# A change to a kernel

A Trainium2 kernel in Tile. Each change is traced through the code before it is run; then its result is given, and at the end why.

## The inputs

The reference program's inputs, by name, type and shape:

~~~text
x: float32 [6250, 160]
src: int32 [200000]
dst: int32 [200000]
edge_attr_10: float32 [200000, 10]
edge_attr_4: float32 [200000, 4]
edge_attr_64: float32 [200000, 64]
node_vec1: float32 [6250, 1]
node_vec1_n2: float32 [6250, 1]
node_vec1_n3: float32 [6250, 1]
L0_gnn_Ws_sc_a: float32 [64, 64]
L0_gnn_Wv_sc_a: float32 [32, 32]
L0_gnn_Ws_sc_c: float32 [64, 64]
L0_gnn_Wv_sc_c: float32 [32, 32]
L0_gnn_Ws_l1_a: float32 [64, 64]
L0_gnn_Wv_l1_a: float32 [32, 32]
L0_gnn_Ws_l1_c: float32 [64, 64]
L0_gnn_Wv_l1_c: float32 [32, 32]
L0_gnn_W_fc1: float32 [10, 100]
L0_gnn_W_fc2: float32 [100, 192]
L0_gnn_Ws_l2_a: float32 [96, 96]
L0_gnn_Wv_l2_a: float32 [96, 96]
L0_gnn_Ws_l2_c: float32 [96, 96]
L0_gnn_Wv_l2_c: float32 [96, 96]
L0_gnn_Ws_l3: float32 [96, 64]
L0_gnn_Wv_l3: float32 [96, 32]
L1_gnn_lin1_ws: float32 [64, 64]
L1_gnn_lin1_wv: float32 [32, 32]
L1_gnn_fc_w1: float32 [64, 64]
L1_gnn_fc_w2: float32 [64, 224]
L1_gnn_sc_ws: float32 [64, 96]
L1_gnn_sc_wv: float32 [32, 32]
L1_gnn_lin2_ws: float32 [96, 96]
L1_gnn_lin2_wv: float32 [128, 32]
~~~

## The kernel

This version passes the check below.

~~~python
import math
from contextlib import ExitStack
import concourse.bass as bass
import concourse.tile as tile
from concourse import mybir
from concourse.masks import make_identity
from concourse._compat import with_exitstack
F32 = mybir.dt.float32
I32 = mybir.dt.int32
AF = mybir.ActivationFunctionType
OP = mybir.AluOpType
AX = mybir.AxisListType
ET = mybir.EngineType
P = 128
N = 6250
E = 200000
S, V = 64, 32
D = S + 3 * V
NB = (N + P - 1) // P
NT = (E + P - 1) // P
W = 32
TMIN, TMAX = 3, 12
NP = NB * P + W
CH = 48
EC = 8
BG = 4
ZERO = 8
ROWS = P * NB + P
EPS = 1e-5
C_S = math.sin(math.pi / 8.0)
C_X = math.cos(math.pi / 8.0)
def plan():
    groups, t = [], 0
    while t < NT:
        n = TMAX
        while n > TMIN:
            u = (t + n) / NT
            if 8 * n * u + u * math.sqrt(P * n) / 4 <= W - 1.4:
                break
            n -= 1
        n = min(n, NT - t)
        groups.append((t, n))
        t += n
    return groups
GROUPS = plan()
NG = len(GROUPS)
def ready():
    after = []
    for b in range(NB - 1):
        u = math.sqrt(P * (b + 1) / N)
        e = E * u + 4.5 * math.sqrt(E * u * (1 - u)) + 64
        after.append(next((g for g, (t, _) in enumerate(GROUPS) if t * P >= e), NG))
    return after + [NG]
READY = ready()
def zeroed(g):
    b = ZERO + 4 + (GROUPS[g][0] + GROUPS[g][1] - 1) // 4
    return NP if b >= NB else b * P
def rows_of(b):
    return min(P, N - b * P)
def edges_of(t):
    return min(P, E - t * P)
@with_exitstack
def kernel_body(ctx: ExitStack, tc: tile.TileContext, a, out):
    nc = tc.nc
    const = ctx.enter_context(tc.tile_pool(name="const", bufs=1))
    prologue = ExitStack()
    pre = prologue.enter_context(tc.tile_pool(name="pre", bufs=1))
    work = prologue.enter_context(tc.tile_pool(name="first", bufs=2))
    psum = ctx.enter_context(tc.tile_pool(name="psum", bufs=2, space=bass.MemoryType.PSUM))
    dram = ctx.enter_context(tc.tile_pool(name="dram", bufs=1, space=bass.MemoryType.DRAM))
    pair = [psum.tile([P, 512], F32, name=f"pair{k}", bufs=1) for k in range(2)]
    tail_n, tail_e = N - (NB - 1) * P, E - (NT - 1) * P
    table = [dram.tile([N, D], F32, name=f"table{i}") for i in range(2)]
    xmid = dram.tile([N, D], F32, name="xmid")
    xown = dram.tile([N, D], F32, name="xown")
    SLOTS = (448, 640)
    acc = [dram.tile([ROWS, SLOTS[i]], F32, name=f"acc{i}") for i in range(2)]
    sm = const.tile([P, 4, NP], F32, name="sm")
    sr = const.tile([P, NP], F32, name="sr")
    def zero(b):
        c = slice(b * P, b * P + P if b < NB - 1 else NP)
        nc.vector.memset(sm[:, :, c], 0.0)
        nc.vector.memset(sr[:, c], 0.0)
    pinned = [True]
    def matmul(*args, **kw):
        r = nc.tensor.matmul(*args, **kw)
        if pinned[0]:
            tc.keep_in_program_order(r)
    def transpose(*args):
        r = nc.tensor.transpose(*args)
        if pinned[0]:
            tc.keep_in_program_order(r)
    chunks = [range(b, min(b + BG, NB - 1)) for b in range(0, NB - 1, BG)] + [range(NB - 1, NB)]
    xs = []
    for bs in chunks:
        x = work.tile([P, BG, D], F32, name="xg", bufs=len(chunks))
        if bs[0] < NB - 1:
            nc.sync.dma_start(x, a["x_main"][:, bs[0]:bs[-1] + 1, :])
        else:
            nc.sync.dma_start(x[:tail_n, 0, :], a["x_tail"])
        xs.append(x)
    first = (const.tile([P, CH, 1], I32, name="src0"), const.tile([P, CH, 4], F32, name="ea0"))
    nc.sync.dma_start(first[0], a["src_main"][:, :CH, :])
    nc.sync.dma_start(first[1], a["ea_main"][:, :CH, :])
    def spread(t, s, v, n, q):
        nc.vector.memset(t, 0.0)
        q.dma_start(t[0:S, 0:n], a[s])
        for k in range(2):
            q.dma_start(t[S + k * V:S + k * V + V, n + k * V:n + k * V + V], a[v])
    l1 = pre.tile([P, 2, P], F32, name="l1")
    l1z = pre.tile([P, 2, V], F32, name="l1z")
    spread(l1[:, 0], "Ws_l1_a", "Wv_l1_a", S, nc.scalar)
    spread(l1[:, 1], "Ws_l1_c", "Wv_l1_c", S, nc.scalar)
    ident = const.tile([P, P], F32, name="ident")
    make_identity(nc, ident)
    for j, (k, q) in enumerate((("a", nc.scalar), ("c", nc.gpsimd))):
        for r in range(0, P, V):
            q.dma_start(l1z[r:r + V, j, :], a[f"Wv_l1_{k}"])
    nv = const.tile([P, NB, 3], F32, name="nv")
    nc.gpsimd.dma_start(nv[:, :NB - 1, :], a["nv_main"])
    nc.gpsimd.dma_start(nv[:tail_n, NB - 1, :], a["nv_tail"])
    fold = const.tile([P, W], F32, name="fold")
    nc.vector.tensor_reduce(fold, ident.rearrange("p (c w) -> p w c", w=W), AX.X, OP.add)
    rest = [const.tile([P, P], F32, name=f"rest{k}") for k in range(3)]
    for t in rest:
        nc.vector.memset(t, 0.0)
    iota = const.tile([P, W], F32, name="iota")
    nc.gpsimd.iota(iota, pattern=[[1, W]], base=0, channel_multiplier=0,
                   allow_small_or_imprecise_dtypes=True)
    d = a["dst"]
    base = const.tile([1, NG], I32, name="base")
    segments, g0 = [], 0
    while g0 < NG:
        g1 = g0
        while g1 < NG and GROUPS[g1][1] == GROUPS[g0][1]:
            g1 += 1
        segments.append((g0, g1))
        g0 = g1
    for g0, g1 in segments:
        t0, n = GROUPS[g0]
        nc.gpsimd.dma_start(base[:, g0:g1], bass.AP(tensor=d.tensor, offset=d.offset + t0 * P,
                                                    ap=[[0, 1], [n * P, g1 - g0]]))
    raw = pre.tile([P, NT], I32, name="raw")
    nc.gpsimd.memset(raw[:, NT - 1:], 0)
    nc.gpsimd.dma_start(raw[:, :NT - 1], a["dst_main"][:, :, 0])
    nc.gpsimd.dma_start(raw[:tail_e, NT - 1:], a["dst_tail"])
    fc1 = [const.tile([P, 100], F32, name="fc1_0"), const.tile([P, P], F32, name="fc1_1")]
    for t in fc1:
        nc.gpsimd.memset(t, 0.0)
    nc.gpsimd.dma_start(fc1[0][0:10], a["W_fc1"])
    fc2 = [const.tile([100, 192], F32, name="fc2_0"), const.tile([P, 224], F32, name="fc2_1")]
    for c0, at, n in ((64, 0, 64), (0, 64, 64), (128, 128, 64)):
        nc.gpsimd.dma_start(fc2[0][:, at:at + n], a["W_fc2"][:, c0:c0 + n])
    w23 = pre.tile([96, 480], F32, name="w23")
    at = 0
    for k, n in (("Ws_l2_a_t", 96), ("Ws_l2_c_t", 96), ("Ws_l3", S),
                 ("Wv_l2_a_t", 96), ("Wv_l2_c_t", 96), ("Wv_l3", V)):
        nc.gpsimd.dma_start(w23[:, at:at + n], a[k])
        at += n
    rm0 = const.tile([96, 4, 2, S + V], F32, name="rm0")
    rr0 = const.tile([64, 2, 2 * V], F32, name="rr0")
    rm1 = const.tile([P, 4, 192], F32, name="rm1")
    rr1 = const.tile([P, 192], F32, name="rr1")
    for t in (rm0, rr0, rm1, rr1):
        nc.gpsimd.memset(t, 0.0)
    limits = pre.tile([1, 2, NG], F32, name="limits")
    nc.gpsimd.memset(limits[:, 0], 0.0)
    for b, g in enumerate(READY):
        if g < NG:
            nc.gpsimd.memset(limits[:, 0, g:min(READY[b + 1], NG)], float(P * (b + 1)))
    g0 = 0
    while g0 < NG:
        g1 = g0
        while g1 < NG and zeroed(g1) == zeroed(g0):
            g1 += 1
        nc.gpsimd.memset(limits[:, 1, g0:g1], float(zeroed(g0) - W))
        g0 = g1
    eps = const.tile([P, 1], F32, name="eps")
    nc.gpsimd.memset(eps, EPS)
    def turn_nodes(bs, x):
        m, n = len(bs), rows_of(bs[0])
        p = psum.tile([P, 512], F32, name="pw", bufs=3)
        for j in range(m):
            transpose(p[:, j * P:j * P + n], x[:n, j, 0:P], ident[:n, :n])
        last = work.tile([P, BG * V], F32, name="xz")
        nc.vector.tensor_copy(last[:n, :m * V].rearrange("p (j d) -> p j d", d=V), x[:n, 0:m, P:D])
        z = pair[0][:, 0:P]
        transpose(z[:m * V, :n], last[:n, :m * V], ident[:n, :n])
        xt = work.tile([P, BG * P], F32, name="xt", bufs=2)
        zt = work.tile([P, P], F32, name="zt", bufs=2)
        w = (m - 1) * P + n
        if (bs[0] // BG) % 2:
            nc.scalar.activation(xt[:, :w], p[:, :w], AF.Copy)
        else:
            nc.vector.tensor_copy(xt[:, :w], p[:, :w])
        nc.scalar.activation(zt[:m * V, :n], z[:m * V, :n], AF.Copy)
        return xt, zt
    def send_nodes(bs, xt, zt):
        n = rows_of(bs[0])
        rows = work.tile([P, BG, D], F32, name="rg", bufs=2)
        qs = []
        for j in range(len(bs)):
            tag, k = (("pg", 2), ("pn", 1), ("pg", 2), (None, 0))[j]
            p = psum.tile([P, 512], F32, name=tag, bufs=k) if tag else pair[1]
            q = p[:n, :2 * D].rearrange("p (w d) -> p w d", w=2)
            matmul(q[:, :, 0:P], xt[:, j * P:j * P + n], l1, start=True, stop=True)
            qs.append(q)
        for j, q in enumerate(qs):
            v = slice(j * V, j * V + V)
            matmul(q[:, :, P:D], zt[v, :n], l1z[v], start=True, stop=True,
                   tile_position=(j * V, 0))
        for j, (b, q) in enumerate(zip(bs, qs)):
            t = rows[:n, j, :]
            nc.scalar.activation(t, q[:, 0, :], AF.Copy, scale=nv[:n, b, 0:1])
            nc.vector.scalar_tensor_tensor(t, q[:, 1, :], nv[:n, b, 1:2], t,
                                           op0=OP.mult, op1=OP.add)
        if n == P:
            nc.sync.dma_start(
                table[0][bs[0] * P:(bs[-1] + 1) * P, :].rearrange("(j p) d -> p j d", p=P),
                rows[:, :len(bs), :])
        else:
            nc.sync.dma_start(table[0][bs[0] * P:N, :], rows[:n, 0, :])
    ones = pre.tile([1, P], F32, name="ones")
    nc.vector.memset(ones, 1.0)
    off = const.tile([P, NT], F32, name="off")
    flag = const.tile([1, 1], I32, name="flag")
    over = pre.tile([P, 1], F32, name="over")
    tops = pre.tile([1, 2], F32, name="tops")
    def check():
        basef = pre.tile([1, NG], F32, name="basef")
        nc.vector.tensor_copy(basef, base)
        nc.vector.tensor_copy(off, raw)
        p = psum.tile([P, 512], F32, name="pw", bufs=3)
        matmul(p[:, :NG], ones, basef, start=True, stop=True)
        for g0, g1 in segments:
            t0, n = GROUPS[g0]
            m = g1 - g0
            o = off[:, t0:t0 + m * n].rearrange("p (g t) -> p g t", t=n)
            nc.vector.tensor_tensor(o, o, p[:, g0:g1, None].to_broadcast([P, m, n]), OP.subtract)
        nc.vector.memset(off[tail_e:, NT - 1:], 0.0)
        ends = pre.tile([P, 2], F32, name="ends")
        nc.vector.tensor_reduce(ends[:, 0:1], off, AX.X, OP.max)
        nc.vector.tensor_reduce(ends[:, 1:2], off, AX.X, OP.min)
        nc.vector.tensor_scalar(ends[:, 0:1], ends[:, 0:1], float(W - 1), None, op0=OP.subtract)
        nc.vector.scalar_tensor_tensor(over, ends[:, 1:2], -1.0, ends[:, 0:1],
                                       op0=OP.mult, op1=OP.max)
        nc.vector.tensor_tensor(limits[:, 0], limits[:, 0], basef, OP.subtract)
        nc.vector.tensor_tensor(limits[:, 1], basef, limits[:, 1], OP.subtract)
        nc.vector.tensor_reduce(tops[:, 1:2], limits, AX.XY, OP.max)
    def checked():
        p = pair[0]
        transpose(p[:1, :P], over, ident)
        nc.vector.tensor_reduce(tops[:, 0:1], p[:1, :P], AX.X, OP.max)
        top = pre.tile([1, 1], F32, name="top")
        nc.vector.tensor_reduce(top, tops, AX.X, OP.max)
        nc.vector.tensor_scalar(flag, top, 0.0, None, op0=OP.is_le)
    previous = None
    for c, (bs, x) in enumerate(zip(chunks, xs)):
        now = bs, turn_nodes(bs, x)
        if previous:
            send_nodes(previous[0], *previous[1])
        previous = now
        if c == 5:
            check()
    send_nodes(previous[0], *previous[1])
    checked()
    r2, r3 = 1.0 / math.sqrt(2.0), 1.0 / math.sqrt(3.0)
    nc.vector.tensor_scalar(fc2[0][:, 160:], fc2[0][:, 160:], r3, None, op0=OP.mult)
    for b in range(ZERO):
        zero(b)
    wsc = [const.tile([P, 2, P], F32, name="wsc"), const.tile([V, 2, V], F32, name="wscz")]
    for j, k in enumerate("ac"):
        spread(wsc[0][:, j], f"Ws_sc_{k}", f"Wv_sc_{k}", S, nc.sync)
        nc.sync.dma_start(wsc[1][:, j], a[f"Wv_sc_{k}"])
    who = [const.tile([P, 288], F32, name="who"), const.tile([V, 2 * V], F32, name="whoz")]
    spread(who[0][:, 0:P], "lin1_ws", "lin1_wv", S, nc.sync)
    spread(who[0][:, P:], "sc_ws", "sc_wv", 96, nc.sync)
    nc.sync.dma_start(who[1][:, 0:V], a["lin1_wv"])
    nc.sync.dma_start(who[1][:, V:], a["sc_wv"])
    r32 = 1.0 / math.sqrt(32.0)
    for o, f in ((who[0][:S], 0.125), (who[0][S:], r32), (who[1], r32)):
        nc.vector.tensor_scalar(o, o, f, None, op0=OP.mult)
    own = const.tile([P, NB, 2], F32, name="own")
    gets = const.tile([P, NB, 2], F32, name="gets")
    half = const.tile([P, NB, 1], F32, name="half")
    for n, bs in ((P, slice(0, NB - 1)), (tail_n, slice(NB - 1, NB))):
        nc.vector.tensor_scalar(own[:n, bs], nv[:n, bs, 0:2], C_S, None, op0=OP.mult)
        nc.vector.tensor_scalar(half[:n, bs], nv[:n, bs, 0:1], 0.5, None, op0=OP.mult)
        m = bs.stop - bs.start
        nc.vector.scalar_tensor_tensor(
            gets[:n, bs], nv[:n, bs, 0:2], C_X / 4.0, nv[:n, bs, 2:3].to_broadcast([n, m, 2]),
            op0=OP.mult, op1=OP.mult)
    p = psum.tile([P, 512], F32, name="pw", bufs=3)
    q = p[:96, :192].rearrange("p (j d) -> p j d", j=2)
    for j in range(2):
        for o, w, m in ((q[:, j, 0:S], w23[:, j * 96:j * 96 + 96], w23[:, 192:256]),
                        (q[:, j, S:], w23[:, 256 + j * 96:352 + j * 96], w23[:, 448:480])):
            matmul(o, w, m, start=True, stop=True)
        for k in range(2):
            matmul(p[k * V:k * V + V, 192 + j * V:224 + j * V],
                   w23[:, 320 + j * 96:352 + j * 96], w23[:, 448:480], start=True, stop=True,
                   tile_position=(0, k * V))
    nc.vector.tensor_copy(rm0[0:64, 0, :, 0:S], q[0:64, :, 0:S])
    nc.vector.tensor_copy(rm0[64:96, 0, :, S:], q[64:96, :, S:])
    for c, at_c, at_d in ((1, (32, 64), 0), (2, (0, 64), 32), (3, (0, 32), 64)):
        for k, r in enumerate(at_c):
            nc.vector.tensor_copy(rm0[r:r + 32, c, :, S:], q[32 * k:32 * k + 32, :, S:])
        nc.vector.tensor_copy(rm0[at_d:at_d + 32, c, :, 0:S], q[64:96, :, 0:S])
    for k in range(2):
        nc.vector.tensor_copy(
            rr0[k * V:k * V + V, :, k * V:k * V + V],
            p[k * V:k * V + V, 192:256].rearrange("p (j d) -> p j d", j=2))
    nc.sync.dma_start(fc1[0][64:74], a["W_fc1"])
    nc.sync.dma_start(fc1[1][:64, :64], a["fc_w1"])
    nc.sync.dma_start(fc1[1][64:, 64:], a["fc_w1"])
    for r in (0, 64):
        for c0, at, n in ((64, 0, 64), (0, 64, 64), (128, 128, 96)):
            nc.sync.dma_start(fc2[1][r:r + 64, at:at + n], a["fc_w2"][:, c0:c0 + n])
    for at, n, f in ((0, 160, 0.125), (160, 32, r3 / 8), (192, 32, r2 / 8)):
        nc.vector.tensor_scalar(fc2[1][:, at:at + n], fc2[1][:, at:at + n], f, None, op0=OP.mult)
    vx, vy, vz = (slice(96 + c * V, 96 + (c + 1) * V) for c in range(3))
    ss = slice(0, 96)
    l2s, l2v = a["lin2_ws"], a["lin2_wv"]
    A0, A1, C0, C1, B, Dd, F = (l2s[0:32], l2s[32:64], l2v[0:32], l2v[32:64], l2v[64:96], l2s[64:96],
                                l2v[96:128])
    rows = (((B, vx), (A0, ss), (B, vy), (A1, ss), (B, vz)),
            ((C0, vx), (F, vz), (C1, vx), (Dd, ss), (F, vy)),
            ((F, vz), (C0, vy), (C1, vy), (F, vx), (Dd, ss)),
            ((F, vy), (Dd, ss), (C0, vz), (F, vx), (C1, vz)))
    pieces = []
    for c, parts in enumerate(rows):
        pieces += [(rm1[32 * k:32 * k + 32, c, v], w) for k, (w, v) in enumerate(parts[:4])]
        pieces.append((rr1[32 * c:32 * c + 32, parts[4][1]], parts[4][0]))
    for o, i in pieces:
        nc.sync.dma_start(o, i)
    fs, fv = 0.25 / math.sqrt(96.0), 0.25 / math.sqrt(128.0)
    for o, f in ((rm1[:, :, 0:96], fs), (rm1[:, :, 96:], fv), (rr1[:, 0:96], fs),
                 (rr1[:, 96:], fv), (rm1[32:64, 1, vz], -1.0), (rm1[96:128, 2, vx], -1.0),
                 (rm1[0:32, 3, vy], -1.0)):
        nc.vector.tensor_scalar(o, o, f, None, op0=OP.mult)
    prologue.close()
    def turned(x, work, tag, bufs):
        n = x.shape[0]
        p = psum.tile([P, 512], F32, name=tag, bufs=bufs)
        transpose(p[:, 0:n], x[:, 0:P], ident[:n, :n])
        transpose(p[:V, P:P + n], x[:, P:D], ident[:n, :n])
        xt = work.tile([P, 2, P], F32, name="xt")
        nc.scalar.activation(xt[:, 0, :n], p[:, 0:n], AF.Copy)
        nc.scalar.activation(xt[:V, 1, :n], p[:V, P:P + n], AF.Copy)
        return xt
    def mixed(xt, n, w, tag, bufs):
        p = psum.tile([P, 512], F32, name=tag, bufs=bufs)
        q = p[:n, :2 * D].rearrange("p (w d) -> p w d", w=2)
        matmul(q[:, :, 0:P], xt[:, 0, :n], w[0], start=True, stop=True)
        matmul(q[:, :, P:D], xt[:V, 1, :n], w[1], start=True, stop=True)
        return q
    def normed(y, mv):
        n = y.shape[0]
        nc.vector.bn_stats(mv[:n, 2:8], y)
        nc.vector.bn_aggr(mv[:n, 0:2], mv[:n, 2:8])
        nc.scalar.activation(mv[:n, 1:2], mv[:n, 1:2], AF.Sqrt, bias=eps[:n])
        nc.vector.reciprocal(mv[:n, 1:2], mv[:n, 1:2])
        nc.vector.tensor_scalar(y, y, mv[:n, 0:1], mv[:n, 1:2], op0=OP.subtract, op1=OP.mult)
    owned = set()
    def own_nodes(b, work):
        n = rows_of(b)
        rows = slice(b * P, b * P + n)
        (fetch, self_part, self_mix), _ = second_nodes(b, work, False, "ne")
        def store():
            nc.scalar.dma_start(xown[rows, :], self_mix()[:n])
            owned.add(b)
        return [fetch, self_part, store]
    def second_nodes(b, work, clear, name="nx"):
        n = rows_of(b)
        rows = slice(b * P, b * P + n)
        st = {}
        def fetch():
            x = st["x"] = work.tile([P, D], F32, name=name, bufs=4 if name == "nx" else 1)
            if b in owned:
                nc.sync.dma_start(x[:n], xown[rows, :])
            else:
                nc.sync.dma_start(x[:n], a["x_main"][:, b, :] if b < NB - 1 else a["x_tail"])
        def self_part():
            st["xs"] = turned(st["x"][:n], work, "pn", 1)
        def self_mix():
            x = st["x"]
            q = mixed(st["xs"], n, wsc, "pn", 1)
            for k in range(2):
                nc.vector.scalar_tensor_tensor(x[:n], q[:, k, :], own[:n, b, k:k + 1], x[:n],
                                               op0=OP.mult, op1=OP.add)
            return x
        def summed():
            p = psum.tile([P, 512], F32, name="pn", bufs=1)
            q = p[:n, :2 * D].rearrange("p (w d) -> p w d", w=2)
            for c in range(4):
                l = sm[:96, c, rows]
                if c < 2:
                    matmul(q[:, :, 0:S + V], l, rm0[:, c], start=(c == 0), stop=False)
                else:
                    v = S + (c - 1) * V
                    matmul(q[:, :, 0:S], l, rm0[:, c, :, 0:S], start=False, stop=False)
                    matmul(q[:, :, v:v + V], l, rm0[:, c, :, S:], start=False, stop=False)
            matmul(q[:, :, S + V:D], sr[:64, rows], rr0, start=False, stop=True)
            y = st["x"][:n]
            for k in range(2):
                nc.vector.scalar_tensor_tensor(y, q[:, k, :], gets[:n, b, k:k + 1], y,
                                               op0=OP.mult, op1=OP.add)
            mv = work.tile([P, 8], F32, name="mv")
            normed(y, mv)
        def turn():
            st["xt"] = turned(st["x"][:n], work, "pn", 1)
        def mix():
            xt = st["xt"]
            p = psum.tile([P, 512], F32, name="pn", bufs=1)
            matmul(p[:n, 0:P], xt[:, 0, :n], who[0][:, :P], start=True, stop=True)
            matmul(p[:n, P:D], xt[:V, 1, :n], who[1][:, :V], start=True, stop=True)
            r = work.tile([P, D], F32, name="nr")
            nc.scalar.activation(r[:n], p[:n, 0:D], AF.Copy, scale=nv[:n, b, 0:1])
            nc.scalar.dma_start(table[1][rows, :], r[:n])
            nc.scalar.dma_start(xmid[rows, :], st["x"][:n])
            if clear:
                nc.vector.memset(sm[:, :, b * P:b * P + P], 0.0)
                nc.vector.memset(sr[:, b * P:b * P + P], 0.0)
        return [fetch] + [self_part, self_mix] * (b not in owned), [summed, turn, mix]
    def last_nodes(b, work, clear):
        n = rows_of(b)
        rows = slice(b * P, b * P + n)
        st = {}
        def fetch():
            x = st["x"] = work.tile([P, D], F32, name="nx", bufs=4)
            nc.sync.dma_start(x[:n], xmid[rows, :])
        def self_part():
            st["xs"] = turned(st["x"][:n], work, "pn", 1)
        def self_mix():
            xt = st["xs"]
            p = psum.tile([P, 512], F32, name="pn", bufs=1)
            matmul(p[:n, 0:160], xt[:, 0, :n], who[0][:, P:], start=True, stop=True)
            matmul(p[:n, 160:192], xt[:V, 1, :n], who[1][:, V:], start=True, stop=True)
            o = st["o"] = work.tile([P, 192], F32, name="no", bufs=4)
            nc.scalar.activation(o[:n], p[:n, 0:192], AF.Copy)
        def summed():
            x, o = st["x"][:n], st["o"][:n]
            p = psum.tile([P, 512], F32, name="pn", bufs=1)
            q = p[:n, :192]
            matmul(q, sr[:, rows], rr1, start=True, stop=False)
            matmul(q[:, 0:160], sm[:, 0, rows], rm1[:, 0, 0:160], start=False, stop=False)
            for c in (1, 2, 3):
                v = slice(96 if c == 2 else 0, 192)
                matmul(q[:, v], sm[:, c, rows], rm1[:, c, v], start=False, stop=(c == 3))
            nc.vector.tensor_tensor(o, q, o, OP.add)
            f = nv[:n, b, 0:1]
            y = work.tile([P, D], F32, name="nr")
            nc.scalar.activation(y[:n, 0:S], o[:, 0:S], AF.Silu, scale=f)
            gate = work.tile([P, V], F32, name="gate")
            nc.scalar.activation(gate[:n], o[:, S:96], AF.Tanh, scale=half[:n, b])
            nc.vector.tensor_scalar(gate[:n], gate[:n], 1.0, half[:n, b], op0=OP.add, op1=OP.mult)
            nc.vector.tensor_tensor(
                y[:n, S:D].rearrange("p (c d) -> p c d", c=3),
                o[:, 96:192].rearrange("p (c d) -> p c d", c=3),
                gate[:n, None, :].to_broadcast([n, 3, V]), OP.mult)
            nc.vector.tensor_tensor(x, y[:n], x, OP.add)
            mv = work.tile([P, 8], F32, name="mv")
            normed(x, mv)
            nc.scalar.dma_start(out[rows, :], x)
        return [fetch, self_part, self_mix], [summed]
    def windows(i, loads, work, inputs_of):
        nw = (192, 224)[i]
        scalar = lambda w, place: (w, V, 0, 2, place, 2)
        vector = lambda w, place, step, c=0, n=3: (w, 0, S + c * V, n, place, step)
        kinds = ((scalar(0, 2), scalar(S, 5), vector(128, 9, 2), vector(160, 0, 3)),
                 (scalar(0, 2), scalar(S, 10), vector(128, 9, 2), vector(160, 5, 3, 0, 2),
                  vector(160, 1, 1, 2, 1), vector(192, 0, 3)))[i]
        sums = (((5, 2, 5), (0, 2, 3), (2, 1, 3), (2, 2, 3)),
                ((9, 1, 5), (2, 1, 5), (0, 2, 5), (0, 1, 5)))[i]
        made = {}
        def scalars(c):
            t0, t1 = c * CH, min((c + 1) * CH, NT)
            m = min(t1, NT - 1) - t0
            if c == 0:
                s, e = first
            else:
                s = loads.tile([P, CH, 1], I32, name="src")
                e = loads.tile([P, CH, 4], F32, name="ea")
                nc.sync.dma_start(s[:, :m], a["src_main"][:, t0:t0 + m, :])
                nc.sync.dma_start(e[:, :m], a["ea_main"][:, t0:t0 + m, :])
            if t1 == NT:
                nc.sync.dma_start(s[:tail_e, m, :], a["src_tail"])
                nc.sync.dma_start(e[:tail_e, m, :], a["ea_tail"])
            made["c", c] = (s, e)
        def of(t):
            if ("c", t // CH) not in made:
                scalars(t // CH)
            s, e = made["c", t // CH]
            k, n = t % CH, edges_of(t)
            return s[:n, k, :], off[:n, t:t + 1], e[:n, k, :]
        def inputs(c):
            e0 = c * EC * P
            n = min(EC * P, E - e0)
            k, of_e = ((10, a["e10"]), (64, a["e64"]))[i]
            e = inputs_of[c % 3]
            for h in range(2):
                if i == 0 and n == EC * P:
                    nc.sync.dma_start(
                        e[h * 64:h * 64 + k].rearrange("p (u m) -> p u m", m=2 * P),
                        of_e[:, e0:e0 + n].rearrange("p (u h m) -> p u h m", h=2, m=2 * P)[:, :, h])
                    continue
                for u in range(0, n, 4 * P):
                    r = u + h * 2 * P
                    m = min(2 * P, n - r)
                    if m > 0:
                        nc.sync.dma_start(e[h * 64:h * 64 + k, u // 2:u // 2 + m],
                                          of_e[:, e0 + r:e0 + r + m])
            made["e", c] = e
        def hidden(u):
            t0 = 4 * u
            c = t0 // EC
            for k in (c, c + 1):
                if ("e", k) not in made and k * EC < NT:
                    inputs(k)
            e = made["e", c]
            n = min(4 * P, E - t0 * P)
            h = work.tile([P, 512], F32, name="h", bufs=2)
            at = (t0 % EC) * P // 2
            m = min(n, 2 * P)
            if i == 0:
                halves = [(0, m)] + [(1, n - m)] * (n > m)
                for j, m in halves:
                    k = slice(64 * j, 64 * j + 64)
                    matmul(pair[j][:100, :m], fc1[0][k], e[k, at:at + m], start=True, stop=True)
                for j, m in halves:
                    nc.scalar.activation(h[:100, 2 * P * j:2 * P * j + m], pair[j][:100, :m], AF.Silu)
            else:
                p = pair[u % 2]
                k = P if n > 2 * P else 64
                if n == 4 * P or n <= 2 * P:
                    parts = ((k, 0, m),)
                else:
                    parts = ((P, 0, n - 2 * P), (64, n - 2 * P, 2 * P))
                for kk, c0, c1 in parts:
                    matmul(p[:kk, c0:c1], fc1[1][:kk, :kk], e[:kk, at + c0:at + c1],
                           start=True, stop=True)
                    nc.scalar.activation(h[:kk, c0:c1], p[:kk, c0:c1], AF.Silu, scale=0.125)
            made["h", u] = h
        def weights(ps):
            for p in ps:
                pw = psum.tile([P, 512], F32, name="pw", bufs=3)
                made["w", p] = pw.rearrange("p (j d) -> p j d", j=2)
            for p, j in [(p, j) for p in ps for j in range(2)] if i == 0 else \
                    [(p, j) for j in range(2) for p in ps]:
                t = 2 * p + j
                if t < NT:
                    h, n = made["h", p // 2], edges_of(t)
                    if i == 0:
                        l, r = h[:100, (t % 4) * P:(t % 4) * P + n], fc2[0]
                    else:
                        k = slice(64 * (p % 2), 64 * (p % 2) + 64)
                        l, r = h[k, j * P:j * P + n], fc2[1][k]
                    matmul(made["w", p][:n, j, :nw], l, r, start=True, stop=True)
        def gather(p):
            g = work.tile([P, 2, D], F32, name="g", bufs=8)
            for j in range(2):
                t = 2 * p + j
                if t < NT:
                    n = edges_of(t)
                    nc.gpsimd.indirect_dma_start(
                        out=g[:n, j, :], out_offset=None, in_=table[i][:, :],
                        in_offset=bass.IndirectOffsetOnAxis(ap=of(t)[0], axis=0))
            made["g", p] = g
        def products(p):
            m = min(2, NT - 2 * p)
            n = P if m == 2 else edges_of(2 * p)
            mid = work.tile([P, 2, 14 * V], F32, name="mid", bufs=6)
            q, g = made["w", p], made["g", p]
            def parts(x, at, step, k):
                u = x[:, :, at:at + V]
                return bass.AP(tensor=u.tensor, offset=u.offset,
                               ap=[u.ap[0], u.ap[1], [step, k], [1, V]])
            for w, w_step, c, k, place, step in kinds:
                nc.vector.tensor_tensor(
                    parts(mid[:n, :m], V * place, V * step, k), parts(g[:n, :m], c, V, k),
                    parts(q[:n, :m], w, w_step, k), OP.mult)
            made["m", p] = mid
        def places(p):
            s = work.tile([P, 2, 4, W], F32, name="sel", bufs=6)
            for j in range(2):
                t = 2 * p + j
                if t < NT:
                    n = edges_of(t)
                    _, w, e = of(t)
                    made["last"] = nc.vector.scalar_tensor_tensor(
                        s[:n, j], iota[:n, None, :].to_broadcast([n, 4, W]), w,
                        e[:, :, None].to_broadcast([n, 4, W]), op0=OP.is_equal, op1=OP.mult)
            made["s", p] = s
        group_of = {}
        for g, (t0, m) in enumerate(GROUPS):
            for t in range(t0, t0 + m):
                group_of[t] = (g, t == t0, t == t0 + m - 1)
        def aggregate(t):
            g, first, last = group_of[t]
            if first:
                made["p", g] = psum.tile([P, 512], F32, name="pg", bufs=2)
            pg = made["p", g]
            n = edges_of(t)
            s, mid = made["s", t // 2], made["m", t // 2]
            for c, (at, step, k) in enumerate(sums):
                o = mid[:n, t % 2, V * at:V * at + V]
                o = bass.AP(tensor=o.tensor, offset=o.offset, ap=[o.ap[0], [V * step, k], [1, V]])
                matmul(pg[32 * c:32 * c + 32, :k * V], s[:n, t % 2, c, :], o,
                       start=first, stop=last, tile_position=(0, 32 * c))
            if last:
                r = work.tile([P, 160], F32, name="r")
                w = (96, P)[i]
                nc.scalar.activation(r[:, :w], pg[:, :w], AF.Copy)
                if i == 0:
                    nc.scalar.activation(r[:32, 96:], pg[:32, 96:160], AF.Copy)
                else:
                    for c in range(4):
                        k = slice(32 * c, 32 * c + 32)
                        nc.scalar.activation(rest[g % 3][k, k], pg[k, P:P + V], AF.Copy)
                made["r", g] = r
        def turn(g):
            r = made["r", g]
            pt = pair[g % 2][:, 2 * P:]
            if i == 0:
                transpose(pt[:96, :P], r[:, :96], ident)
                transpose(pt[:64, P:P + W], r[:32, 96:160], ident[:32, :32])
            else:
                transpose(pt[:, :P], r[:, :P], ident)
                matmul(pt[:, P:P + W], rest[g % 3], fold, start=True, stop=True)
            with tc.issue_after(made["last"].ins):
                b = nc.vector.value_load(base[0:1, g:g + 1], min_val=0, max_val=NP - W)
            at = bass.ds(b, W)
            h, k = ((96, 64), (P, P))[i]
            nc.vector.tensor_tensor(
                sm[:h, :, at], pt[:h, :P].rearrange("p (c w) -> p c w", c=4), sm[:h, :, at], OP.add)
            made["last"] = nc.vector.tensor_tensor(sr[:k, at], pt[:k, P:P + W], sr[:k, at], OP.add)
        units = (NT + 3) // 4
        pairs_of = lambda u: [p for p in (2 * u, 2 * u + 1) if 2 * p < NT]
        waiting, turned_to = [], 0
        nodes, left = (second_nodes, last_nodes)[i], list(range(NB))
        prepared, coming, going = [], [], []
        later, early = list(range(NB // 2, NB)) if i == 0 else [], []
        def prepare():
            if early:
                early.pop(0)()
            elif not coming and left and len(prepared) < 2:
                b = left.pop(0)
                if b in later:
                    later.remove(b)
                first_, then = nodes(b, work, i == 0)
                first_.pop(0)()
                coming.extend(first_)
                coming.append((b, then))
            elif len(coming) > 1:
                coming.pop(0)()
            elif later:
                early.extend(own_nodes(later.pop(0), work))
                early.pop(0)()
            if len(coming) == 1:
                prepared.append(coming.pop())
        def proceed(ends):
            if not going and prepared and READY[prepared[0][0]] <= ends:
                going.extend(prepared.pop(0)[1])
            if going:
                going.pop(0)()
            return going or prepared
        for u in range(-4, units + 1):
            before = turned_to
            if i == 0 and ZERO + 4 + u < NB:
                zero(ZERO + 4 + u)
            if u + 4 < units:
                for p in pairs_of(u + 4):
                    gather(p)
            if 0 <= u + 2 < units:
                weights(pairs_of(u + 2))
            if 0 <= u + 3 < units:
                hidden(u + 3)
            if 0 <= u + 2 < units:
                for p in pairs_of(u + 2):
                    places(p)
                    products(p)
            if u >= 0:
                ended, waiting = waiting, []
                for t in range(4 * u, min(4 * u + 4, NT)):
                    if t == 4 * u + 2:
                        prepare()
                    aggregate(t)
                    if group_of[t][2]:
                        waiting.append(group_of[t][0])
                for g in ended:
                    turn(g)
                    turned_to = g + 1
                proceed(turned_to if u + 3 > units else before)
        for g in waiting:
            turn(g)
        while coming or left:
            prepare()
        while proceed(NG):
            pass
    def general(i, loads, work):
        slots = SLOTS[i]
        parts, hid = ((10, 100), (64, 64))[i]
        nw = (192, 224)[i]
        zeros = work.tile([P, 704], F32, name="zeros", bufs=1)
        nc.gpsimd.memset(zeros, 0.0)
        rows = acc[i].rearrange("(p r) d -> p r d", p=P)
        for r in range(ROWS // P):
            nc.sync.dma_start(rows[:, r, :], zeros[:, :slots])
        pos = work.tile([P, 1], F32, name="pos", bufs=1)
        nc.gpsimd.iota(pos, pattern=[[0, 1]], base=0, channel_multiplier=1,
                       allow_small_or_imprecise_dtypes=True)
        trash = work.tile([P, 1], F32, name="trash", bufs=1)
        nc.vector.tensor_scalar(trash, pos, float(N), None, op0=OP.add)
        before = work.tile([P, P], F32, name="before", bufs=1)
        nc.gpsimd.iota(before, pattern=[[1, P]], base=0, channel_multiplier=0,
                       allow_small_or_imprecise_dtypes=True)
        nc.vector.tensor_scalar(before, before, pos, None, op0=OP.is_lt)
        def body(t, n):
            at = bass.ds(t, 1) if n == P else None
            e = loads.tile([P, EC * P], F32, name="e", bufs=2)
            es = bass.ds(t * P, n) if n == P else slice(E - n, E)
            nc.sync.dma_start(e[:parts, :n], a[("e10", "e64")[i]][:, es])
            s = loads.tile([P, CH, 1], I32, name="src")
            ea = loads.tile([P, CH, 4], F32, name="ea")
            ds_ = loads.tile([P, CH], I32, name="raw")
            for o, nm in ((s[:n, 0, :], "src"), (ea[:n, 0, :], "ea"), (ds_[:n, 0:1], "dst")):
                if n == P:
                    v = a[nm + "_main"][:, at, :].rearrange("p o d -> p (o d)")
                else:
                    v = a[nm + "_tail"]
                nc.sync.dma_start(o, v)
            dstf = work.tile([P, 1], F32, name="dstf")
            nc.vector.tensor_copy(dstf[:n], ds_[:n, 0:1])
            g = work.tile([P, 2, D], F32, name="g", bufs=8)
            g = g[:n, 0, :]
            nc.gpsimd.indirect_dma_start(
                out=g, out_offset=None, in_=table[i][:, :],
                in_offset=bass.IndirectOffsetOnAxis(ap=s[:n, 0, :], axis=0))
            ph = psum.tile([P, 512], F32, name="pn", bufs=1)
            nc.tensor.matmul(ph[:hid, :n], fc1[i][:parts, :hid], e[:parts, :n],
                             start=True, stop=True)
            h = work.tile([P, 512], F32, name="h", bufs=3)
            nc.scalar.activation(h[:hid, :n], ph[:hid, :n], AF.Silu, scale=(1.0, 0.125)[i])
            pw = psum.tile([P, 512], F32, name="pw", bufs=3)
            nc.tensor.matmul(pw[:n, :nw], h[:hid, :n], fc2[i][:hid, :nw], start=True, stop=True)
            pr = psum.tile([P, 512], F32, name="pn", bufs=1)
            nc.tensor.matmul(pr[:n, :n], dstf[:n].to_broadcast([n, n]), ident[:n, :n],
                             start=True, stop=True)
            eq = work.tile([P, P], F32, name="eq", bufs=1)
            nc.vector.tensor_scalar(eq[:n, :n], pr[:n, :n], dstf[:n], None, op0=OP.is_equal)
            dup = work.tile([P, P], F32, name="dup", bufs=1)
            nc.vector.tensor_tensor(dup[:n, :n], eq[:n, :n], before[:n, :n], OP.mult)
            some = work.tile([P, 1], F32, name="some")
            nc.vector.tensor_reduce(some[:n], dup[:n, :n], AX.X, OP.max)
            to = work.tile([P, 1], I32, name="to")
            nc.vector.scalar_tensor_tensor(to[:n], some[:n], trash[:n], dstf[:n],
                                           op0=OP.mult, op1=OP.max)
            mid = work.tile([P, 704], F32, name="zeros2", bufs=1)
            A, C = [(64, V), (96, V)], [(0, V), (32, V)]
            B, Dd, F = (128, V), (160, V), (192, V)
            gs = [(0, V), (32, V)]
            gx = [(S + c * V, V) for c in range(3)]
            a0, a1 = ((A[k], gs[k], 0) for k in range(2))
            bx, by, bz = ((B, gx[c], 0) for c in range(3))
            c0, c1 = ([(C[k], gs[k], c) for c in range(4)] for k in range(2))
            dx, dy, dz = ((Dd, gx[c], 1 + c) for c in range(3))
            f = lambda v, c: (F, gx[v], c)
            if i == 0:
                put = [a0, a1, bx, dx, c0[1], c1[1], c0[2], dy, c1[2], c0[3], c1[3], dz, by, bz]
            else:
                put = [bx, a0, by, a1, c0[1], f(1, 1), c1[1], dx, f(0, 2), c0[2], c1[2], f(2, 2),
                       f(0, 3), dz, c0[3], f(1, 3), bz, f(2, 1), dy, c1[3]]
            c0 = 0
            for (w0, m), (g0, _), c in put:
                nc.vector.scalar_tensor_tensor(
                    mid[:n, c0:c0 + m], pw[:n, w0:w0 + m], ea[:n, 0, c:c + 1], g[:, g0:g0 + m],
                    op0=OP.mult, op1=OP.mult)
                c0 += m
            assert c0 == slots, (c0, slots)
            rows_ = work.tile([P, 704], F32, name="zeros", bufs=1)
            for h0 in range(0, slots, 352):
                w = min(352, slots - h0)
                pm = psum.tile([P, 512], F32, name="pg", bufs=2)
                nc.tensor.matmul(pm[:n, :w], eq[:n, :n], mid[:n, h0:h0 + w], start=True, stop=True)
                nc.scalar.activation(rows_[:n, h0:h0 + w], pm[:n, :w], AF.Copy)
            nc.gpsimd.indirect_dma_start(
                out=acc[i][:, :], out_offset=bass.IndirectOffsetOnAxis(ap=to[:n], axis=0),
                in_=rows_[:n, :slots], in_offset=None, compute_op=OP.add)
        with tc.For_i(0, NT - 1, 1) as t:
            body(t, P)
        body(NT - 1, tail_e)
        h = (96, P)[i]
        into = [(h * k, h, lambda c, k=k: sm[:h, k, c]) for k in range(4)]
        into.append((4 * h, slots - 4 * h, lambda c: sr[:slots - 4 * h, c]))
        for b in range(NB):
            n = rows_of(b)
            r = work.tile([P, 704], F32, name="zeros", bufs=1)
            nc.sync.dma_start(r[:n, :slots], acc[i][b * P:b * P + n, :])
            for c0, m, to in into:
                p = psum.tile([P, 512], F32, name="pg", bufs=2)
                nc.tensor.transpose(p[:m, :n], r[:n, c0:c0 + m], ident[:n, :n])
                nc.vector.tensor_copy(to(slice(b * P, b * P + n)), p[:m, :n])
    ok = nc.values_load(flag[0:1, 0:1], min_val=0, max_val=1)
    with tc.If(ok > 0) as cmp:
        with tc.tile_pool(name="loads", bufs=2) as loads, \
                tc.tile_pool(name="edges", bufs=2) as work:
            inputs_of = [loads.tile([P, EC * P // 2], F32, name=f"e{k}", bufs=1) for k in range(3)]
            for e in inputs_of:
                nc.vector.memset(e, 0.0)
            for i in range(2):
                windows(i, loads, work, inputs_of)
    with cmp.Else():
        pinned[0] = False
        owned.clear()
        for i in range(2):
            with tc.tile_pool(name=f"loads{i}", bufs=2) as loads, \
                    tc.tile_pool(name=f"edges{i}", bufs=2) as work:
                general(i, loads, work)
                for b in range(NB):
                    for steps in (second_nodes, last_nodes)[i](b, work, False):
                        for step in steps:
                            step()
def _blocks(name, v):
    import numpy as _np
    v = v.reshape(v.shape[0], -1)
    full = v.shape[0] // P
    main = v[:full * P].reshape(full, P, v.shape[1]).transpose(1, 0, 2)
    return {name + "_main": _np.ascontiguousarray(main),
            name + "_tail": _np.ascontiguousarray(v[full * P:])}
def kernel(**inputs):
    import numpy as _np
    import concourse.bacc as _bacc
    import concourse.tile as _tile
    from concourse import mybir as _mybir
    from concourse.bass_utils import run_bass_kernel_spmd as _run
    i = {k: _np.asarray(v) for k, v in inputs.items()}
    x = i["x"]
    vec = x[:, S:].reshape(N, V, 3).transpose(0, 2, 1).reshape(N, 3 * V)
    nv = _np.concatenate([i["node_vec1"], i["node_vec1_n2"], i["node_vec1_n3"]], axis=1)
    arrays = {
        **_blocks("x", _np.concatenate([x[:, :S], vec], axis=1)), **_blocks("nv", nv),
        **_blocks("src", i["src"]), **_blocks("dst", i["dst"]), **_blocks("ea", i["edge_attr_4"]),
        "dst": i["dst"], "e10": i["edge_attr_10"].T, "e64": i["edge_attr_64"].T,
    }
    for k, v in i.items():
        if k.startswith(("L0_gnn_", "L1_gnn_")):
            name = k[len("L0_gnn_"):]
            arrays.update({name + "_t": v.T} if "_l2_" in name else {name: v})
    arrays = {f"in_{k}": _np.ascontiguousarray(v) for k, v in arrays.items()}
    nc = _bacc.Bacc("TRN2", target_bir_lowering=False, num_devices=1)
    args = {k[3:]: nc.dram_tensor(k, v.shape, _mybir.dt.from_np(v.dtype), kind="ExternalInput").ap()
            for k, v in arrays.items()}
    out = nc.dram_tensor("out_0", (N, D), F32, kind="ExternalOutput").ap()
    with _tile.TileContext(nc) as tc:
        kernel_body(tc, args, out)
    r = _run(nc, [arrays], core_ids=[0])
    got = r.results[0]["out_0"]
    vec = got[:, S:].reshape(N, 3, V).transpose(0, 2, 1).reshape(N, 3 * V)
    return _np.ascontiguousarray(_np.concatenate([got[:, :S], vec], axis=1))
~~~

## The check

Each version is built for the chip and then run in the instruction-level simulator with its race detector on. The run must end, and the outputs must be finite and agree with the reference within bounds. A version can fail by a data race, a semaphore race, a deadlock, NaN or inf, wrong values, a read of memory that it has not written, or a refusal by the build. The simulator fills memory that was never written with NaN and refuses most reads of bytes that still belong to an earlier tile. Tile gives a tile its slot at its first write; tiles of one tag take their slots in the order in which the code first writes them, while other ready work may be reordered; a deadlock over slots is found when the kernel is built. The race detector takes semaphore waits and drains, with what follows from them, as order. Queue order serves between TensorE's matmuls and transposes, except in the row-tile case below; on another engine it does not order a compute instruction's write after an earlier compute instruction's read, whatever the distance. It also counts as data races, when nothing orders them, two engines on one PSUM bank and 32-partition quadrant, reads included; two matmuls from different row tiles of one tiling mode into one bank and quadrant; and two Pool instructions in which different Q7 cores both read or both write the same 16 partitions, the cores being counted from each operand's start partition. A wait on an engine's compute instruction covers its earlier compute instructions. Most reads of SBUF or PSUM bytes last written under another tensor's name are refused, padding included.

## Change 1, to the kernel above

~~~diff
--- before.py
+++ after.py
@@ -90,7 +90,7 @@
         r = nc.tensor.transpose(*args)
         if pinned[0]:
             tc.keep_in_program_order(r)
-    chunks = [range(b, min(b + BG, NB - 1)) for b in range(0, NB - 1, BG)] + [range(NB - 1, NB)]
+    chunks = [range(NB - 1, NB)] + [range(b, min(b + BG, NB - 1)) for b in range(0, NB - 1, BG)]
     xs = []
     for bs in chunks:
         x = work.tile([P, BG, D], F32, name="xg", bufs=len(chunks))
@@ -104,18 +104,21 @@
     nc.sync.dma_start(first[1], a["ea_main"][:, :CH, :])
     def spread(t, s, v, n, q):
         nc.vector.memset(t, 0.0)
+        fill(t, s, v, n, q)
+    def fill(t, s, v, n, q):
         q.dma_start(t[0:S, 0:n], a[s])
         for k in range(2):
             q.dma_start(t[S + k * V:S + k * V + V, n + k * V:n + k * V + V], a[v])
     l1 = pre.tile([P, 2, P], F32, name="l1")
     l1z = pre.tile([P, 2, V], F32, name="l1z")
-    spread(l1[:, 0], "Ws_l1_a", "Wv_l1_a", S, nc.scalar)
-    spread(l1[:, 1], "Ws_l1_c", "Wv_l1_c", S, nc.scalar)
+    nc.vector.memset(l1, 0.0)
     ident = const.tile([P, P], F32, name="ident")
     make_identity(nc, ident)
     for j, (k, q) in enumerate((("a", nc.scalar), ("c", nc.gpsimd))):
-        for r in range(0, P, V):
-            q.dma_start(l1z[r:r + V, j, :], a[f"Wv_l1_{k}"])
+        fill(l1[:, j], f"Ws_l1_{k}", f"Wv_l1_{k}", S, q)
+        w = a[f"Wv_l1_{k}"]
+        q.dma_start(l1z[:, j, :], bass.AP(tensor=w.tensor, offset=w.offset,
+                                          ap=[[0, P // V], [V, V], [1, V]]))
     nv = const.tile([P, NB, 3], F32, name="nv")
     nc.gpsimd.dma_start(nv[:, :NB - 1, :], a["nv_main"])
     nc.gpsimd.dma_start(nv[:tail_n, NB - 1, :], a["nv_tail"])
@@ -189,7 +192,7 @@
         xt = work.tile([P, BG * P], F32, name="xt", bufs=2)
         zt = work.tile([P, P], F32, name="zt", bufs=2)
         w = (m - 1) * P + n
-        if (bs[0] // BG) % 2:
+        if (bs[0] // BG) % 2 and m > 1:
             nc.scalar.activation(xt[:, :w], p[:, :w], AF.Copy)
         else:
             nc.vector.tensor_copy(xt[:, :w], p[:, :w])
@@ -226,44 +229,80 @@
     flag = const.tile([1, 1], I32, name="flag")
     over = pre.tile([P, 1], F32, name="over")
     tops = pre.tile([1, 2], F32, name="tops")
-    def check():
-        basef = pre.tile([1, NG], F32, name="basef")
-        nc.vector.tensor_copy(basef, base)
-        nc.vector.tensor_copy(off, raw)
+    base_of = pre.tile([P, NG], F32, name="base_of")
+    basef = pre.tile([1, NG], F32, name="basef")
+    def bases():
+        nc.gpsimd.tensor_copy(basef, base)
+        nc.gpsimd.tensor_copy(off, raw)
         p = psum.tile([P, 512], F32, name="pw", bufs=3)
         matmul(p[:, :NG], ones, basef, start=True, stop=True)
+        nc.scalar.activation(base_of, p[:, :NG], AF.Copy)
+    def check():
         for g0, g1 in segments:
             t0, n = GROUPS[g0]
             m = g1 - g0
             o = off[:, t0:t0 + m * n].rearrange("p (g t) -> p g t", t=n)
-            nc.vector.tensor_tensor(o, o, p[:, g0:g1, None].to_broadcast([P, m, n]), OP.subtract)
-        nc.vector.memset(off[tail_e:, NT - 1:], 0.0)
-        ends = pre.tile([P, 2], F32, name="ends")
-        nc.vector.tensor_reduce(ends[:, 0:1], off, AX.X, OP.max)
-        nc.vector.tensor_reduce(ends[:, 1:2], off, AX.X, OP.min)
+            nc.gpsimd.tensor_tensor(o, o, base_of[:, g0:g1, None].to_broadcast([P, m, n]),
+                                    OP.subtract)
+        nc.gpsimd.memset(off[tail_e:, NT - 1:], 0.0)
+        nc.gpsimd.tensor_tensor(limits[:, 0], limits[:, 0], basef, OP.subtract)
+        nc.gpsimd.tensor_tensor(limits[:, 1], basef, limits[:, 1], OP.subtract)
+    ends = pre.tile([P, 2], F32, name="ends")
+    reduces = [lambda: nc.vector.tensor_reduce(ends[:, 0:1], off, AX.X, OP.max),
+               lambda: nc.vector.tensor_reduce(ends[:, 1:2], off, AX.X, OP.min),
+               lambda: nc.vector.tensor_reduce(tops[:, 1:2], limits, AX.XY, OP.max)]
+    def checked():
         nc.vector.tensor_scalar(ends[:, 0:1], ends[:, 0:1], float(W - 1), None, op0=OP.subtract)
         nc.vector.scalar_tensor_tensor(over, ends[:, 1:2], -1.0, ends[:, 0:1],
                                        op0=OP.mult, op1=OP.max)
-        nc.vector.tensor_tensor(limits[:, 0], limits[:, 0], basef, OP.subtract)
-        nc.vector.tensor_tensor(limits[:, 1], basef, limits[:, 1], OP.subtract)
-        nc.vector.tensor_reduce(tops[:, 1:2], limits, AX.XY, OP.max)
-    def checked():
         p = pair[0]
         transpose(p[:1, :P], over, ident)
         nc.vector.tensor_reduce(tops[:, 0:1], p[:1, :P], AX.X, OP.max)
         top = pre.tile([1, 1], F32, name="top")
         nc.vector.tensor_reduce(top, tops, AX.X, OP.max)
         nc.vector.tensor_scalar(flag, top, 0.0, None, op0=OP.is_le)
+    def composed():
+        p = psum.tile([P, 512], F32, name="pw", bufs=3)
+        for j in range(2):
+            for c0, w, m in ((j * 96, w23[:, j * 96:j * 96 + 96], w23[:, 192:256]),
+                             (j * 96 + S, w23[:, 256 + j * 96:352 + j * 96], w23[:, 448:480])):
+                matmul(p[:96, c0:c0 + m.shape[1]], w, m, start=True, stop=True)
+            for k in range(2):
+                matmul(p[k * V:k * V + V, 192 + j * V:224 + j * V],
+                       w23[:, 320 + j * 96:352 + j * 96], w23[:, 448:480], start=True, stop=True,
+                       tile_position=(0, k * V))
+        c = pre.tile([96, 256], F32, name="composed")
+        nc.scalar.activation(c, p[:96, :256], AF.Copy)
+        q = c[:, :192].rearrange("p (j d) -> p j d", j=2)
+        places = [(rm0[0:64, 0, :, 0:S], q[0:64, :, 0:S]), (rm0[64:96, 0, :, S:], q[64:96, :, S:])]
+        for c_, at_c, at_d in ((1, (32, 64), 0), (2, (0, 64), 32), (3, (0, 32), 64)):
+            for k, r in enumerate(at_c):
+                places.append((rm0[r:r + 32, c_, :, S:], q[32 * k:32 * k + 32, :, S:]))
+            places.append((rm0[at_d:at_d + 32, c_, :, 0:S], q[64:96, :, 0:S]))
+        for k in range(2):
+            places.append((rr0[k * V:k * V + V, :, k * V:k * V + V],
+                           c[k * V:k * V + V, 192:256].rearrange("p (j d) -> p j d", j=2)))
+        return [lambda o=o, i=i: nc.vector.tensor_copy(o, i) for o, i in places]
     previous = None
     for c, (bs, x) in enumerate(zip(chunks, xs)):
         now = bs, turn_nodes(bs, x)
         if previous:
             send_nodes(previous[0], *previous[1])
         previous = now
-        if c == 5:
+        if c == 4:
+            bases()
             check()
+        if c == 6:
+            small = composed()
+        if c > 6:
+            for step in small[:3]:
+                step()
+            small = small[3:]
+        if c >= 8 and reduces:
+            reduces.pop(0)()
+    assert not small and not reduces
+    checked()
     send_nodes(previous[0], *previous[1])
-    checked()
     r2, r3 = 1.0 / math.sqrt(2.0), 1.0 / math.sqrt(3.0)
     nc.vector.tensor_scalar(fc2[0][:, 160:], fc2[0][:, 160:], r3, None, op0=OP.mult)
     for b in range(ZERO):
@@ -290,26 +329,6 @@
         nc.vector.scalar_tensor_tensor(
             gets[:n, bs], nv[:n, bs, 0:2], C_X / 4.0, nv[:n, bs, 2:3].to_broadcast([n, m, 2]),
             op0=OP.mult, op1=OP.mult)
-    p = psum.tile([P, 512], F32, name="pw", bufs=3)
-    q = p[:96, :192].rearrange("p (j d) -> p j d", j=2)
-    for j in range(2):
-        for o, w, m in ((q[:, j, 0:S], w23[:, j * 96:j * 96 + 96], w23[:, 192:256]),
-                        (q[:, j, S:], w23[:, 256 + j * 96:352 + j * 96], w23[:, 448:480])):
-            matmul(o, w, m, start=True, stop=True)
-        for k in range(2):
-            matmul(p[k * V:k * V + V, 192 + j * V:224 + j * V],
-                   w23[:, 320 + j * 96:352 + j * 96], w23[:, 448:480], start=True, stop=True,
-                   tile_position=(0, k * V))
-    nc.vector.tensor_copy(rm0[0:64, 0, :, 0:S], q[0:64, :, 0:S])
-    nc.vector.tensor_copy(rm0[64:96, 0, :, S:], q[64:96, :, S:])
-    for c, at_c, at_d in ((1, (32, 64), 0), (2, (0, 64), 32), (3, (0, 32), 64)):
-        for k, r in enumerate(at_c):
-            nc.vector.tensor_copy(rm0[r:r + 32, c, :, S:], q[32 * k:32 * k + 32, :, S:])
-        nc.vector.tensor_copy(rm0[at_d:at_d + 32, c, :, 0:S], q[64:96, :, 0:S])
-    for k in range(2):
-        nc.vector.tensor_copy(
-            rr0[k * V:k * V + V, :, k * V:k * V + V],
-            p[k * V:k * V + V, 192:256].rearrange("p (j d) -> p j d", j=2))
     nc.sync.dma_start(fc1[0][64:74], a["W_fc1"])
     nc.sync.dma_start(fc1[1][:64, :64], a["fc_w1"])
     nc.sync.dma_start(fc1[1][64:, 64:], a["fc_w1"])
~~~

### Trace

1. Hunks in order.
- `chunks`: the tail chunk (block 48) goes first; `xg` keeps `bufs=len(chunks)`.
- `fill` is split out of `spread`; `l1` gets one memset; `l1[:, 1]` is filled from the gpsimd queue; `l1z[:, j, :]` gets one broadcast DMA.
- `turn_nodes`: the engine choice gains `and m > 1`.
- New `base_of` in `pre`, with `basef` and `ends` moved out of `check()`; `bases()` uses Pool copies, a `pw` matmul and a ScalarE copy; `check()` moves to Pool; three reduces are deferred; `checked()` takes two vector ops.
- `composed()` builds `rm0`/`rr0` through an SBUF tile "composed", with 13 deferred copies.
- The loop is rescheduled; `checked()` comes before the last `send_nodes`; the old `rm0` block is removed.

2. Counts. NB = 49, tail_n = 6250 − 6144 = 106. NT = 1563, tail_e = 200000 − 199936 = 64. There are 13 chunks, c = 0..12. `places` holds 2 + 3×3 + 2 = 13 entries; c = 7..12 take 3, 3, 3, 3, 1, 0. `reduces` pop at c = 8, 9, 10. The assert holds. The `c` inside `composed` is local to it.

3. Tail first. c = 0: bs = [48], m = 1, n = 106, w = 106. `48 // 4 = 12` is even, so the vector copy runs as before; full chunks have m = 4. `xt`, `zt` (bufs=2): turn(c) precedes send(c−1), which releases the slot that turn(c+1) needs. The first send uses one `pg` slot, reads `xt[:, 0:106]` and `zt[0:32, :106]`, all written by turn(0). `table[0][6144:N]` is disjoint from the other rows.

4. `l1` and `l1z`. The memset covers all of `l1`; the fills write [0:64, 0:64], [64:96, 64:96], [96:128, 96:128] per j, after it by Tile's dependency. The source pattern `[[0, 4], [32, 32], [1, 32]]` yields 4×32×32 elements, and the destination is 128×32. Partition 32r+i gets row i, as in the four old DMAs. The Trainium skill, "DMA: Bandwidth & Descriptors", says a source may repeat while a destination element may not; each destination element is named once. Dtypes match.

5. `pw` slots (bufs=3). Allocation order: turn 0..4, bases, turn 5, 6, composed, turn 7... The tile of `bases` is released by `nc.scalar.activation(base_of, p[:, :NG], AF.Copy)`, which needs only the matmul; `basef` needs only the `base` DMAs. The tile of `composed` is released by one activation. No cycle forms. Pool operands `basef`, `base`, `off`, `raw`, `base_of`, `limits` are all SBUF, so Pool touches no PSUM.

6. Pool neighbours. `tensor_copy(off, raw)` and the segment subtractions start at partition 0 on 128 partitions, so core k meets partitions 16k..16k+15 each time. `raw` was written by `memset(raw[:, NT - 1:], 0)` and DMAs. Then `nc.gpsimd.memset(off[tail_e:, NT - 1:], 0.0)` starts at partition 64: counted from its start, cores 0–3 write partitions 64–127, while cores 4–7 write those partitions in the segment subtractions. Is it ordered? Column NT−1 belongs to the last segment, whose subtraction writes `off[:, ..NT-1]`, so the memset has a write-after-write dependency on the Pool instruction just before it. With a wait on that instruction, the rule "a wait on an engine's compute instruction covers its earlier compute instructions" closes earlier segments too. Whether Tile emits a semaphore for a same-engine write-after-write on Pool is not in the printed lines. The following `limits` instructions touch partition 0 only, core 0 in every instruction, including the earlier `limits` memsets. A possible race, resting on the builder.

7. Deferred reduces. They read `off` (fully written) and `limits` (both halves written before and in `check()` at c = 4). `checked()` reads `ends[:, 0:1]`, `ends[:, 1:2]` and `tops`, written at c = 8, 9, 10 and in `checked()` itself. `transpose(p[:1, :P], over, ident)` writes `pair[0][:1, :128]` after turn(12) transposed into `pair[0][:, 0:P]`; the reader `activation(zt..., z...)` is on the same tile, so Tile orders the overwrite after it. The last `send_nodes` reads `zt` in SBUF and uses `pair[1]`. This closes.

8. `composed()` writes into `p`. For j = 0: `p[:96, 0:64]` (w23[:, 192:256], 64 columns) and `p[:96, 64:96]`. For j = 1: `p[:96, 96:160]` and `p[:96, 160:192]`. The k loop: `p[k * V:k * V + V, 192 + j * V:224 + j * V]` with k = 0, 1 gives partitions 0–31 and 32–63, columns 192–223 (j = 0) and 224–255 (j = 1). So columns 192–255 are written on partitions 0–63 only. Each matmul has `start=True, stop=True`; the Trainium skill, "PSUM — Partial Sum Buffer", says that flag clears bits and not data, so earlier outputs survive and unwritten bytes keep old contents.

9. The new read. `nc.scalar.activation(c, p[:96, :256], AF.Copy)` reads partitions 0–95, columns 0–255. Who writes `p[64:96, 192:256]` under this tile? No line in step 8 does. The removed block read only `q` (columns 0–191, 96 partitions) and `p[k * V:k * V + V, 192:256]` for k = 0, 1, all written regions.

10. What those bytes hold. This is the ninth `pw` allocation over three slots; the first three (turn 0, 1, 2) each took a fresh slot. A slot of turn 1 or 2 had all 128 partitions × 512 columns written by the four transposes. The slot of turn 0 had only columns 0–105 written then, but rotation gives it turn 3 next, a full write; if it were never reused, the bytes would be unwritten instead. In every case the 32×64 corner is either an earlier tile's data or never written. The check refuses most reads of bytes that still belong to an earlier tile. That the corner of `c` is never used by `places` (its `192:256` slices take partitions 0–63) does not help, since the activation itself performs the read.

11. Remaining places. The copies in `places` have one SBUF input each and start at partitions 0, 32 or 64, after the Pool memsets of `rm0`, `rr0`. SBUF growth in `pre` is about 1 KiB for "composed" plus 4·NG bytes for `base_of`, freed by `prologue.close()` before the larger edge pools open. PSUM tags are unchanged: 2 + 3 + 2 + 1 = 8 banks.

12. Weighing. The read of `p[64:96, 192:256]` at c = 6 is certain on every schedule and lies in the prologue that always runs. The Pool memset at partition 64 at c = 4 may come earlier but is only possible, and closes if Tile places the wait for its dependency. A build refusal of the broadcast DMA or a Pool op is not shown by any line. The forecast is a refused read of stale PSUM bytes in `composed()`.

Verdict before the run: it reads memory that it has not written, or goes out of bounds (chance of passing: 4 in 100).

### Result

The version read memory that it had not written, or went out of bounds.

~~~text
RuntimeError: Attempt to read data for psum tensor pw_465 (id: 27) accessed memory that's potentially conflicting with
  - pw_382 (line 237, id: 18)
~~~

## Trying a fix

Steps 9 and 10 found this: `pw_465` is the tile of `composed()`. The conflicting `pw_382` (line 237) is the tile of `bases()`, three allocations earlier on a rotating slot. Nothing writes partitions 64 to 95, columns 192 to 255; the copy must leave them out.

~~~diff
--- before.py
+++ after.py
@@ -273,5 +273,6 @@
                        tile_position=(0, k * V))
         c = pre.tile([96, 256], F32, name="composed")
-        nc.scalar.activation(c, p[:96, :256], AF.Copy)
+        nc.scalar.activation(c[:, :192], p[:96, :192], AF.Copy)
+        nc.scalar.activation(c[:2 * V, 192:], p[:2 * V, 192:256], AF.Copy)
         q = c[:, :192].rearrange("p (j d) -> p j d", j=2)
         places = [(rm0[0:64, 0, :, 0:S], q[0:64, :, 0:S]), (rm0[64:96, 0, :, S:], q[64:96, :, S:])]
~~~

Both ScalarE copies now read only bytes that the matmuls of `composed()` wrote, and `places` reads only the parts of `c` that they fill: columns 0 to 191 on 96 partitions, then 192 to 255 on partitions 0 to 63. No tile grows and no slot is added. The remaining risk is a fault hidden behind this one, chiefly the Pool memset of `off` that starts at partition 64; its overlap with the last subtraction likely brings a wait. Chance of passing: 77 in 100.

The patched version passed the check.

The run confirms that the two narrower ScalarE copies satisfy the check, and the patch cures the fault by removing the unwritten corner from the read; it was not run on a chip. It adds one ScalarE instruction, takes back nothing else of the change, and adds no order beyond what the second copy brings. The run shows no race at the Pool memset of `off`, but not which wait orders it. No other printed place needs the same mending.

## Why change 1 failed

The deciding rule is the check's: most reads of bytes that still belong to an earlier tile, this ScalarE copy's among them, are refused, whether or not the values are used later. By a hand count, `plan()` gives roughly 280 groups, so the matmul in `bases()` also wrote the corner's columns. Before the change, the vector copies took only written slices straight out of `p`.

Only the checker objects: the Trainium skill, "PSUM — Partial Sum Buffer", says unwritten bytes keep old data that ScalarE can read, and no entry of `places` uses that corner of `c`.

The trace in hindsight. Steps 8 and 9 decided it and hold: the first lists the matmul outputs, the second asks who writes `p[64:96, 192:256]`. Step 10 named only transposes as earlier writers, although step 5 had placed `bases` sixth. Step 6 left a Pool race open at `nc.gpsimd.memset(off[tail_e:, NT - 1:], 0.0)`; the patched version keeps that line and passes, so the checker finds no race there. The broadcast DMA into `l1z` and the Pool operations also build and pass.

To carry over. When several slice copies out of a PSUM tile are merged into one rectangular copy, list the partitions and columns that earlier instructions, matmuls or others, write under that tile's name and check that the rectangle lies inside their union.
